# First FFN trip peeled out of the runtime loops, with the "is there an earlier chunk" tests gathered into one helper used by PE, ACT, DVE and Pool

A Trainium2 kernel in raw Bass, reviewed for correctness before it was run.

## The reference

~~~python
import numpy as np
import jax
import jax.numpy as jnp
def _softmax(x, axis=-1):
    return jax.nn.softmax(x, axis=axis)
def _gelu(x):
    return jax.nn.gelu(x, approximate=True)
def _silu(x):
    return jax.nn.silu(x)
def _sigmoid(x):
    return jax.nn.sigmoid(x)
def _layernorm(x, axis=-1, eps=1e-05):
    m = jnp.mean(x, axis=axis, keepdims=True)
    v = jnp.var(x, axis=axis, keepdims=True)
    return (x - m) / jnp.sqrt(v + eps)
def _scatter_add(tgt, idx, src, axis=0):
    return tgt.at[idx].add(src)
def _segment_sum(src, seg, n):
    return jax.ops.segment_sum(src, seg, n)
kernel_name = 'mk_flamingo_gated_d1_seqx_r8_d7b428'
def setup_inputs(seed: int=0):
    np.random.seed(seed)
    _w = jnp.asarray
    def _rec_inputs():
        import jax
        import jax.numpy as jnp
        _rk = jax.random.key(seed)
        x = -0.0003929 + 0.9999 * jax.random.normal(jax.random.fold_in(_rk, 1), (64, 64, 128), jnp.float32)
        _lenS = 64 - jax.random.randint(jax.random.fold_in(_rk, 7), (64,), 0, max(1, 64 // 4) + 1, jnp.int32)
        _lenS2 = 64 - jax.random.randint(jax.random.fold_in(_rk, 8), (64,), 0, max(1, 64 // 4) + 1, jnp.int32)
        _ctx_1024P = jax.random.normal(jax.random.fold_in(_rk, 11), (64, 16, 128), jnp.float32)
        _ctx_1024c = jax.random.dirichlet(jax.random.fold_in(_rk, 511), 0.3 * jnp.ones((16,), jnp.float32), (64, 64))
        _ctx_1024t = jnp.einsum('bsk,bkd->bsd', _ctx_1024c, _ctx_1024P)
        _ctx_1024t = _ctx_1024t * jax.lax.rsqrt(jnp.mean(jnp.square(_ctx_1024t)) + 1e-12) * 0.953939
        ctx_1024 = 2.81802e-05 + 1.00001 * (_ctx_1024t + 0.3 * jax.random.normal(jax.random.fold_in(_rk, 611), (64, 64, 128), jnp.float32))
        _g = jax.random.normal(jax.random.fold_in(_rk, 9001), (2, 1), jnp.float32)
        _g = jnp.sign(_g) * jnp.maximum(jnp.abs(_g), 1.0) + (_g == 0) * 1.0
        g_xattn = _g[0]
        g_ffn = _g[1]
        return (x, ctx_1024, g_xattn, g_ffn)
    x, ctx_1024, g_xattn, g_ffn = _rec_inputs()
    def _L0_xattn_setup():
        import jax, jax.numpy as jnp
        import numpy as np
        B, T, D = (8, 256, 128)
        key = jax.random.key(seed)
        kq, kk, kv = jax.random.split(key, 3)
        return {'query': jax.random.normal(kq, (B, T, D), dtype=jnp.float32), 'key': jax.random.normal(kk, (B, T, D), dtype=jnp.float32), 'value': jax.random.normal(kv, (B, T, D), dtype=jnp.float32)}
    _L0_xattn_all = _L0_xattn_setup()
    _L0_xattn_in = {k: v for k, v in _L0_xattn_all.items() if k in ()}
    del _L0_xattn_all
    def _L0_ffn_setup():
        import jax, jax.numpy as jnp
        import numpy as np
        DIM = 128
        HIDDEN = 384
        SCALE = 1.0 / 127.0
        def _dequant(w_int, dtype):
            return w_int.astype(dtype) * jnp.asarray(SCALE, dtype)
        key = jax.random.key(seed)
        k_x, k_g, k_u, k_d = jax.random.split(key, 4)
        x = jax.random.normal(k_x, (4, 256, DIM), dtype=jnp.float32)
        w_gate = jax.random.randint(k_g, (HIDDEN, DIM), -127, 128, dtype=jnp.int32)
        w_up = jax.random.randint(k_u, (HIDDEN, DIM), -127, 128, dtype=jnp.int32)
        w_down = jax.random.randint(k_d, (DIM, HIDDEN), -127, 128, dtype=jnp.int32)
        return {'x': x, 'w_gate': w_gate, 'w_up': w_up, 'w_down': w_down}
    _L0_ffn_all = _L0_ffn_setup()
    _L0_ffn_in = {k: v for k, v in _L0_ffn_all.items() if k in ('w_gate', 'w_up', 'w_down')}
    del _L0_ffn_all
    return {'x': x, 'ctx_1024': ctx_1024, 'g_xattn': g_xattn, 'g_ffn': g_ffn, 'L0_ffn_w_gate': _L0_ffn_in['w_gate'], 'L0_ffn_w_up': _L0_ffn_in['w_up'], 'L0_ffn_w_down': _L0_ffn_in['w_down']}
def reference(x, ctx_1024, g_xattn, g_ffn, L0_ffn_w_gate, L0_ffn_w_up, L0_ffn_w_down):
    import jax
    import jax.numpy as jnp
    def _L0_xattn_ref(query, key, value):
        import jax, jax.numpy as jnp
        import numpy as np
        B, T, D = (8, 256, 128)
        d = query.shape[-1]
        scores = jnp.einsum('bqd,bkd->bqk', query, key) * d ** (-0.5)
        tril = jnp.tril(jnp.ones((query.shape[1], key.shape[1]), dtype=bool))
        scores = jnp.where(tril, scores, -jnp.inf)
        attn = jax.nn.softmax(scores, axis=-1)
        return jnp.einsum('bqk,bkd->bqd', attn, value)
    def _L0_ffn_ref(x, w_gate, w_up, w_down):
        import jax, jax.numpy as jnp
        import numpy as np
        DIM = 128
        HIDDEN = 384
        SCALE = 1.0 / 127.0
        def _dequant(w_int, dtype):
            return w_int.astype(dtype) * jnp.asarray(SCALE, dtype)
        wg = _dequant(w_gate, x.dtype)
        wu = _dequant(w_up, x.dtype)
        wd = _dequant(w_down, x.dtype)
        gate = jnp.einsum('bsd,hd->bsh', x, wg)
        up = jnp.einsum('bsd,hd->bsh', x, wu)
        h = jax.nn.silu(gate) * up
        return jnp.einsum('bsh,dh->bsd', h, wd)
    x = x + jnp.tanh(g_xattn[0]) * _L0_xattn_ref(_layernorm(x, axis=-1), ctx_1024, ctx_1024)
    x = x + jnp.tanh(g_ffn[0]) * _L0_ffn_ref(_layernorm(x, axis=-1), L0_ffn_w_gate, L0_ffn_w_up, L0_ffn_w_down)
    return x
_drawn_inputs = setup_inputs
def setup_inputs(seed=0):
    import zlib
    import numpy as np
    out = dict(_drawn_inputs(seed))
    spreads = {}
    factors = {}
    for name, (base, spread) in spreads.items():
        noise = np.random.default_rng([zlib.crc32(name.encode()), seed]).standard_normal(out[name].shape)
        drawn = base * np.exp(spread * noise) if base else spread * noise
        out[name] = jnp.asarray(drawn.astype(out[name].dtype))
    for name, factor in factors.items():
        out[name] = (out[name] * factor).astype(out[name].dtype)
    return out
~~~

## The kernel before

This version passed the check below.

~~~python
from contextlib import ExitStack
import concourse.bass as bass
from concourse import mybir
F32 = mybir.dt.float32
F32R = mybir.dt.float32r
BF16 = mybir.dt.bfloat16
I32 = mybir.dt.int32
ALU = mybir.AluOpType
ACT = mybir.ActivationFunctionType
AX_X = mybir.AxisListType.X
P = 128
EPS = 1e-5
WEIGHT_SCALE = 1.0 / 127.0
MASKED = -1e30
TILES = 4
ROWS = TILES * P
HID = 3
def build(nc, x, ctx, g_xattn, g_ffn, w_gate, w_up, w_down, out):
    B, S, D = x.shape
    H = w_gate.shape[0]
    assert D == P and S == P // 2 and H == HID * P and (B * S) % ROWS == 0
    CHUNKS = B * S // ROWS
    LOOP = (0, CHUNKS - 3)
    SCORE_SCALE = float(D) ** -0.5
    x_rows = x.rearrange("b s d -> (b s) d").rearrange("(c t p) d -> c p t d", t=TILES, p=P)
    out_rows = out.rearrange("b s d -> (b s) d").rearrange("(c t p) d -> c p t d", t=TILES, p=P)
    ctx_rows = ctx.rearrange("(c u gh) s d -> c u s gh d", u=2, gh=4)
    with ExitStack() as stack:
        def sb(name, shape, dt=F32):
            return stack.enter_context(nc.sbuf_tensor(name, shape, dt))
        def psum(name):
            return stack.enter_context(nc.psum_tensor(name, [P, 512], F32))
        def sem(name):
            return stack.enter_context(nc.semaphore(name))
        x_norm_in = sb("x_norm_in", [P, TILES, D])
        x_resid = sb("x_resid", [P, TILES, D])
        ctx_keys = sb("ctx_keys", [P, 4, D])
        ctx_values = sb("ctx_values", [P, 4, D])
        ident = sb("ident", [P, P])
        ident_bf = sb("ident_bf", [P, P], BF16)
        mask = sb("mask", [P, TILES, S], BF16)
        minus_half = sb("minus_half", [P, TILES])
        gates_in = sb("gates_in", [P, 2])
        gates = sb("gates", [P, 2])
        down_scale = sb("down_scale", [P, 1])
        carrier = sb("carrier", [P, 2])
        w_int = sb("w_int", [P, 3, H], I32)
        w_nat = sb("w_nat", [P, 3, H])
        wg = sb("wg", [P, H], F32R)
        wu = sb("wu", [P, H], F32R)
        wd = sb("wd", [P, HID, D])
        bn1 = sb("bn1", [P, TILES, 6])
        mom1 = sb("mom1", [P, TILES, 2])
        negmean1 = sb("negmean1", [P, TILES])
        vareps1 = sb("vareps1", [P, TILES])
        rstd1 = sb("rstd1", [P, TILES])
        xn = sb("xn", [P, TILES, D])
        xnT = sb("xnT", [P, ROWS])
        ctxT = sb("ctxT", [P, ROWS])
        rowmax = sb("rowmax", [P, TILES])
        shifted = sb("shifted", [P, TILES, S])
        probs = sb("probs", [P, TILES, S])
        rowsum = sb("rowsum", [P, TILES])
        rrec = sb("rrec", [P, TILES])
        coef = sb("coef", [P, TILES])
        probsT = sb("probsT", [P, 2 * P])
        attn = sb("attn", [P, TILES, D])
        x1 = sb("x1", [P, CHUNKS, TILES, D])
        bn2 = sb("bn2", [P, TILES, 6])
        mom2 = sb("mom2", [P, TILES, 2])
        negmean2 = sb("negmean2", [P, TILES])
        vareps2 = sb("vareps2", [P, TILES])
        rstd2 = sb("rstd2", [P, TILES])
        shift2 = sb("shift2", [P, TILES])
        x1n = sb("x1n", [P, TILES, D])
        x1T_hi = sb("x1T_hi", [P, ROWS], F32R)
        x1T_lo = sb("x1T_lo", [P, ROWS], F32R)
        tanh_g = sb("tanh_g", [P, HID, ROWS])
        gated = sb("gated", [P, HID, ROWS])
        hT = sb("hT", [P, HID, ROWS])
        ffn = sb("ffn", [P, TILES, D])
        y = sb("y", [P, TILES, D])
        ps_x = psum("ps_x")
        ps_c = psum("ps_c")
        ps_s = psum("ps_s")
        ps_v = psum("ps_v")
        ps_h = [psum(f"ps_h{i}") for i in range(3)]
        ps_d = psum("ps_d")
        w_loaded = [sem(f"w_loaded{i}") for i in range(3)]
        g_loaded = sem("g_loaded")
        xa_loaded, xb_loaded = sem("xa_loaded"), sem("xb_loaded")
        ck_loaded, cv_loaded = sem("ck_loaded"), sem("cv_loaded")
        stored = sem("stored")
        pool_setup = sem("pool_setup")
        dve_setup = sem("dve_setup")
        consts_ready = sem("consts_ready")
        gates_ready = sem("gates_ready")
        w_cast = sem("w_cast")
        wT_in_psum = sem("wT_in_psum")
        w_ready = sem("w_ready")
        bn1_done, mom1_done, ve1_done = sem("bn1_done"), sem("mom1_done"), sem("ve1_done")
        rstd1_done, xn_done = sem("rstd1_done"), sem("xn_done")
        xT_in_psum, cT_in_psum = sem("xT_in_psum"), sem("cT_in_psum")
        xT_copied, cT_copied = sem("xT_copied"), sem("cT_copied")
        scores_done, rowmax_done, shifted_done = sem("scores_done"), sem("rowmax_done"), sem("shifted_done")
        probs_done, rowsum_done, rrec_done, coef_done = sem("probs_done"), sem("rowsum_done"), sem("rrec_done"), sem("coef_done")
        pT_in_psum, pT_copied, pv_done, pv_scaled = sem("pT_in_psum"), sem("pT_copied"), sem("pv_done"), sem("pv_scaled")
        x1_done = sem("x1_done")
        bn2_done, mom2_done, ve2_done = sem("bn2_done"), sem("mom2_done"), sem("ve2_done")
        rstd2_pow, rstd2_done, x1n_done = sem("rstd2_pow"), sem("rstd2_done"), sem("x1n_done")
        x1T_in_psum, hi_done, lo_done = sem("x1T_in_psum"), sem("hi_done"), sem("lo_done")
        gate_done, up_done = sem("gate_done"), sem("up_done")
        tanh_done, gated_done, h_done = sem("tanh_done"), sem("gated_done"), sem("h_done")
        down_done, down_scaled, y_done = sem("down_done"), sem("down_scaled"), sem("y_done")
        def steps(engine, step, first=-3, loop_end=LOOP[1]):
            def active(c):
                return {n: 0 <= c + ahead < CHUNKS
                        for n, ahead in (("norm1", 3), ("attend", 2), ("norm2", 1), ("ffn", 0))}
            for c in range(first, LOOP[0]):
                step(c, active(c))
            with engine.Fori(LOOP[0], loop_end) as c:
                step(c, active(LOOP[0]))
            for c in range(loop_end, CHUNKS):
                step(c, active(c))
        block = stack.enter_context(nc.Block())
        @block.sync
        def _(sp):
            def load_xa(j):
                sp.dma_start(x_norm_in[:], x_rows[j]).then_inc(xa_loaded, 16)
            def load_xb(j):
                sp.dma_start(x_resid[:], x_rows[j]).then_inc(xb_loaded, 16)
            def load_ctx(dst, j, loaded):
                for u in range(2):
                    sp.dma_start(dst[64 * u:64 * u + 64], ctx_rows[j, u]).then_inc(loaded, 16)
            load_xa(0)
            load_ctx(ctx_keys, 0, ck_loaded)
            for n, w in enumerate((w_gate, w_up)):
                sp.dma_start(w_int[:, n, :].rearrange("p (k d) -> p k d", k=HID),
                             w.rearrange("(k p) d -> p k d", p=P)).then_inc(w_loaded[n], 16)
            sp.dma_start(w_int[:, 2, :], w_down).then_inc(w_loaded[2], 16)
            sp.dma_start(gates_in[:, 0:1], g_xattn.partition_broadcast(P)).then_inc(g_loaded, 16)
            sp.dma_start(gates_in[:, 1:2], g_ffn.partition_broadcast(P)).then_inc(g_loaded, 16)
            load_ctx(ctx_values, 0, cv_loaded)
            load_xb(0)
            sp.wait_ge(xn_done, 1)
            load_xa(1)
            def step(c, on):
                if on["norm1"] and not (isinstance(c, int) and (c + 4 >= CHUNKS or c == -3)):
                    sp.wait_ge(xn_done, c + 4)
                    load_xa(c + 4)
                if on["attend"] and not (isinstance(c, int) and c + 3 >= CHUNKS):
                    sp.wait_ge(cT_in_psum, c + 3)
                    load_ctx(ctx_keys, c + 3, ck_loaded)
                    sp.wait_ge(pv_done, c + 3)
                    load_ctx(ctx_values, c + 3, cv_loaded)
                    sp.wait_ge(x1_done, c + 3)
                    load_xb(c + 3)
                if on["ffn"]:
                    sp.wait_ge(y_done, c + 1)
                    sp.dma_start(out_rows[c], y[:]).then_inc(stored, 16)
            steps(sp, step, loop_end=CHUNKS - 4)
            sp.wait_ge(stored, 16 * CHUNKS)
        @block.tensor
        def _(pe):
            pe.wait_ge(pool_setup, 2)
            for n, bank in enumerate((ps_v, ps_h[0], ps_h[1])):
                pe.wait_ge(w_cast, n + 1)
                for k in range(HID):
                    mm = pe.transpose(bank[:, k * P:(k + 1) * P], w_nat[:, n, k * P:(k + 1) * P], ident[:])
                mm.then_inc(wT_in_psum, 1)
            def transposes_in(n):
                pe.wait_ge(xn_done, n + 1)
                if not (isinstance(n, int) and n == 0):
                    pe.wait_ge(lo_done, n - 1) if not isinstance(n, int) or n >= 2 else None
                for t in range(TILES):
                    mm = pe.transpose(ps_x[:, t * P:(t + 1) * P], xn[:, t, :], ident[:])
                mm.then_inc(xT_in_psum, 1)
                pe.wait_ge(ck_loaded, 32 * (n + 1))
                if not isinstance(n, int) or n >= 1:
                    pe.wait_ge(pT_copied, n)
                for gh in range(TILES):
                    mm = pe.transpose(ps_c[:, gh * P:(gh + 1) * P], ctx_keys[:, gh, :], ident[:])
                mm.then_inc(cT_in_psum, 1)
            def scores(n):
                if isinstance(n, int) and n == 0:
                    pe.wait_ge(consts_ready, 1)
                    pe.wait_ge(pool_setup, 4)
                else:
                    pe.wait_ge(pv_scaled, n)
                pe.matmul(ps_s[:, 0:TILES * S], ident_bf[:], mask[:].rearrange("p t s -> p (t s)"),
                          start=True, stop=False, skip_group_check=True)
                pe.wait_ge(xT_copied, n + 1)
                pe.wait_ge(cT_copied, n + 1)
                for slot in range(TILES):
                    g, u = slot // 2, slot % 2
                    for half in range(2):
                        q0 = (2 * u + g) * P + 64 * half
                        k0 = (2 * g + half) * P + 64 * u
                        mm = pe.matmul(ps_s[64 * half:64 * half + 64, slot * S:(slot + 1) * S],
                                       xnT[:, q0:q0 + 64], ctxT[:, k0:k0 + 64],
                                       start=False, stop=True, skip_group_check=True)
                mm.then_inc(scores_done, 1)
            def probs_transposes(n):
                pe.wait_ge(probs_done, n + 1)
                for g in range(2):
                    mm = pe.transpose(ps_c[:, g * P:(g + 1) * P],
                                      probs[:, 2 * g:2 * g + 2, :].rearrange("p t s -> p (t s)"), ident[:])
                mm.then_inc(pT_in_psum, 1)
            def values(n):
                pe.wait_ge(pT_copied, n + 1)
                pe.wait_ge(cv_loaded, 32 * (n + 1))
                pe.matmul(ps_v[:, 256:258], ident_bf[:], ident_bf[:, 0:2], start=True, stop=True)
                for g in range(2):
                    for half in range(2):
                        for u in range(2):
                            dst = (ps_v[:, g * P:(g + 1) * P], ps_s[:, 256 + g * P:256 + (g + 1) * P])[u]
                            mm = pe.matmul(dst[64 * half:64 * half + 64, :],
                                           probsT[64 * u:64 * u + 64, g * P + 64 * half:g * P + 64 * half + 64],
                                           ctx_values[64 * u:64 * u + 64, 2 * g + half, :], start=True, stop=True)
                mm.then_inc(pv_done, 1)
            def transposes_mid(m):
                pe.wait_ge(x1n_done, m + 1)
                for t in range(TILES):
                    mm = pe.transpose(ps_x[:, t * P:(t + 1) * P], x1n[:, t, :], ident[:])
                mm.then_inc(x1T_in_psum, 1)
            def gate_up(c, k):
                if k == 0:
                    pe.wait_ge(lo_done, c + 1)
                else:
                    pe.wait_ge(h_done, HID * c + k - 1)
                for mm_no, part in enumerate((x1T_hi, x1T_lo)):
                    mm = pe.matmul(ps_h[2 * k % 3][:], wg[:, k * P:(k + 1) * P], part[:],
                                   start=mm_no == 0, stop=mm_no == 1)
                mm.then_inc(gate_done, 1)
                pe.wait_ge(gated_done, HID * c + k)
                for mm_no, part in enumerate((x1T_hi, x1T_lo)):
                    mm = pe.matmul(ps_h[(2 * k + 1) % 3][:], wu[:, k * P:(k + 1) * P], part[:],
                                   start=mm_no == 0, stop=mm_no == 1)
                mm.then_inc(up_done, 1)
            def down(c, k):
                pe.wait_ge(h_done, HID * c + k + 1)
                if k == 0:
                    pe.wait_ge(down_scaled, c)
                for t in range(TILES):
                    mm = pe.matmul(ps_d[:, t * P:(t + 1) * P], hT[:, k, t * P:(t + 1) * P], wd[:, k, :],
                                   start=(k == 0 and t == 0), stop=(k == HID - 1), skip_group_check=True)
                if k == HID - 1:
                    mm.then_inc(down_done, 1)
            def step(c, on):
                if on["ffn"] and isinstance(c, int) or not isinstance(c, int):
                    pass
                if on["attend"]:
                    transposes_in(c + 2)
                if on["ffn"]:
                    gate_up(c, 0)
                if on["attend"]:
                    scores(c + 2)
                if on["ffn"]:
                    gate_up(c, 1)
                    down(c, 0)
                if on["attend"]:
                    probs_transposes(c + 2)
                if on["ffn"]:
                    gate_up(c, 2)
                if on["attend"]:
                    values(c + 2)
                if on["ffn"]:
                    down(c, 1)
                if on["norm2"]:
                    transposes_mid(c + 1)
                if on["ffn"]:
                    down(c, 2)
            for c in range(-3, 0):
                if c == -1:
                    pe.wait_ge(w_ready, 3)
                step(c, dict(norm1=True, attend=c >= -2, norm2=c >= -1, ffn=False))
            with pe.Fori(*LOOP) as c:
                step(c, dict(attend=True, norm2=True, ffn=True))
            for c in range(LOOP[1], CHUNKS):
                step(c, dict(attend=c + 2 < CHUNKS, norm2=c + 1 < CHUNKS, ffn=True))
        @block.scalar
        def _(act):
            act.wait_ge(g_loaded, 32)
            act.activation(gates[:], gates_in[:], ACT.Tanh).then_inc(gates_ready, 1)
            act.wait_ge(gates_ready, 1)
            act.mul(down_scale[:], gates[:, 1:2], 0.5 * WEIGHT_SCALE ** 3).then_inc(gates_ready, 1)
            def copies_in(n):
                act.wait_ge(xT_in_psum, n + 1)
                if not isinstance(n, int) or n >= 1:
                    act.wait_ge(scores_done, n)
                act.copy(xnT[:], ps_x[:]).then_inc(xT_copied, 1)
                act.wait_ge(cT_in_psum, n + 1)
                act.copy(ctxT[:], ps_c[:]).then_inc(cT_copied, 1)
            def exponentials(n):
                act.wait_ge(shifted_done, n + 1)
                if not isinstance(n, int) or n >= 1:
                    act.wait_ge(pT_in_psum, n)
                    act.wait_ge(rowsum_done, n)
                act.activation(probs[:], shifted[:], ACT.Exp, scale=SCORE_SCALE).then_inc(probs_done, 1)
            def copy_probsT(n):
                act.wait_ge(pT_in_psum, n + 1)
                if not isinstance(n, int) or n >= 1:
                    act.wait_ge(pv_done, n)
                act.copy(probsT[:], ps_c[:, 0:2 * P]).then_inc(pT_copied, 1)
            def scale_values(n):
                act.wait_ge(pv_done, n + 1)
                act.wait_ge(coef_done, n + 1)
                if not isinstance(n, int) or n >= 1:
                    act.wait_ge(x1_done, n)
                for slot in range(TILES):
                    g, u = slot // 2, slot % 2
                    src = (ps_v[:, g * P:(g + 1) * P], ps_s[:, 256 + g * P:256 + (g + 1) * P])[u]
                    op = act.activation(attn[:, 2 * u + g, :], src, ACT.Copy, scale=coef[:, slot:slot + 1])
                op.then_inc(pv_scaled, 1)
            def normalise2(m):
                act.wait_ge(rstd2_done, m + 1)
                if not isinstance(m, int) or m >= 1:
                    act.wait_ge(x1T_in_psum, m)
                for t in range(TILES):
                    op = act.activation(x1n[:, t, :], x1[:, m, t, :], ACT.Identity,
                                        scale=rstd2[:, t:t + 1], bias=shift2[:, t:t + 1])
                op.then_inc(x1n_done, 1)
            def high_part(m):
                act.wait_ge(x1T_in_psum, m + 1)
                if not isinstance(m, int) or m >= 1:
                    act.wait_ge(up_done, HID * m)
                act.copy(x1T_hi[:], ps_x[:]).then_inc(hi_done, 1)
            def tanh_gate(c, k):
                act.wait_ge(gate_done, HID * c + k + 1)
                act.activation(tanh_g[:, k, :], ps_h[2 * k % 3][:], ACT.Tanh,
                               scale=0.5 * WEIGHT_SCALE).then_inc(tanh_done, 1)
            def scale_down(c):
                act.wait_ge(down_done, c + 1)
                act.wait_ge(y_done, c)
                act.activation(ffn[:].rearrange("p t d -> p (t d)"), ps_d[:], ACT.Copy,
                               scale=down_scale[:, 0:1]).then_inc(down_scaled, 1)
            def step(c, on):
                if on["attend"]:
                    copies_in(c + 2)
                if on["ffn"]:
                    tanh_gate(c, 0)
                if on["attend"]:
                    exponentials(c + 2)
                if on["ffn"]:
                    tanh_gate(c, 1)
                if on["attend"]:
                    copy_probsT(c + 2)
                if on["ffn"]:
                    tanh_gate(c, 2)
                if on["norm2"]:
                    normalise2(c + 1)
                if on["attend"]:
                    scale_values(c + 2)
                if on["norm2"]:
                    high_part(c + 1)
                if on["ffn"]:
                    scale_down(c)
            act.wait_ge(gates_ready, 2)
            steps(act, step)
        @block.vector
        def _(dve):
            def stats(src, bn, mom, negmean, vareps, bn_done, mom_done, ve_done, j):
                for t in range(TILES):
                    op = dve.bn_stats(bn[:, t, :], src(t))
                op.then_inc(bn_done, 1)
                dve.wait_ge(bn_done, j + 1)
                dve.memset(carrier[:, 0:1], 0.0)
                for t in range(TILES):
                    op = dve.bn_aggr(mom[:, t, :], bn[:, t, :])
                op.then_inc(mom_done, 1)
                dve.wait_ge(mom_done, j + 1)
                dve.tensor_scalar(negmean[:], mom[:, :, 0], -1.0, None, ALU.mult)
                dve.tensor_scalar(vareps[:], mom[:, :, 1], EPS, None, ALU.add).then_inc(ve_done, 1)
            def stats1(j):
                dve.wait_ge(xa_loaded, 16 * (j + 1))
                if not isinstance(j, int) or j >= 1:
                    dve.wait_ge(xn_done, j)
                stats(lambda t: x_norm_in[:, t, :], bn1, mom1, negmean1, vareps1, bn1_done, mom1_done, ve1_done, j)
            def stats2(m):
                dve.wait_ge(x1_done, m + 1)
                if not isinstance(m, int) or m >= 1:
                    dve.wait_ge(rstd2_done, m)
                stats(lambda t: x1[:, m, t, :], bn2, mom2, negmean2, vareps2, bn2_done, mom2_done, ve2_done, m)
            def softmax_shift(n):
                dve.wait_ge(scores_done, n + 1)
                sc = ps_s[:, 0:TILES * S].rearrange("p (t s) -> p t s", t=TILES)
                dve.reduce_max(rowmax[:], sc, AX_X).then_inc(rowmax_done, 1)
                dve.wait_ge(rowmax_done, n + 1)
                if not isinstance(n, int) or n >= 1:
                    dve.wait_ge(probs_done, n)
                dve.tensor_tensor(shifted[:], sc, rowmax[:].unsqueeze(2).to_broadcast([P, TILES, S]),
                                  ALU.subtract).then_inc(shifted_done, 1)
            def softmax_sum(n):
                dve.wait_ge(probs_done, n + 1)
                dve.reduce_sum(rowsum[:], probs[:], AX_X).then_inc(rowsum_done, 1)
                dve.wait_ge(rowsum_done, n + 1)
                dve.reciprocal(rrec[:], rowsum[:]).then_inc(rrec_done, 1)
                dve.wait_ge(rrec_done, n + 1)
                if not isinstance(n, int) or n >= 1:
                    dve.wait_ge(pv_scaled, n)
                if isinstance(n, int) and n == 0:
                    dve.wait_ge(gates_ready, 1)
                dve.tensor_scalar(coef[:], rrec[:], gates[:, 0:1], None, ALU.mult).then_inc(coef_done, 1)
            def low_part(m):
                dve.wait_ge(hi_done, m + 1)
                dve.tensor_tensor(x1T_lo[:], ps_x[:], x1T_hi[:].bitcast(F32), ALU.subtract).then_inc(lo_done, 1)
            def gate_times(c, k):
                dve.wait_ge(tanh_done, HID * c + k + 1)
                dve.scalar_tensor_tensor(out=gated[:, k, :], in0=tanh_g[:, k, :], scalar=1.0,
                                         in1=ps_h[2 * k % 3][:], op0=ALU.add, op1=ALU.mult).then_inc(gated_done, 1)
            def up_times(c, k):
                dve.wait_ge(up_done, HID * c + k + 1)
                dve.wait_ge(gated_done, HID * c + k + 1)
                if k == 0:
                    dve.wait_ge(down_done, c)
                dve.tensor_tensor(hT[:, k, :], gated[:, k, :], ps_h[(2 * k + 1) % 3][:],
                                  ALU.mult).then_inc(h_done, 1)
            def step(c, on):
                if on["norm2"]:
                    stats2(c + 1)
                if on["ffn"]:
                    gate_times(c, 0)
                    up_times(c, 0)
                if on["attend"]:
                    softmax_shift(c + 2)
                if on["norm1"]:
                    stats1(c + 3)
                if on["ffn"]:
                    gate_times(c, 1)
                    up_times(c, 1)
                if on["attend"]:
                    softmax_sum(c + 2)
                if on["ffn"]:
                    gate_times(c, 2)
                    up_times(c, 2)
                if on["norm2"]:
                    low_part(c + 1)
            dve.wait_ge(pool_setup, 2)
            dve.tensor_copy(ident_bf[:], ident[:]).then_inc(consts_ready, 1)
            step(-3, dict(norm1=True, attend=False, norm2=False, ffn=False))
            for n in range(3):
                dve.wait_ge(w_loaded[n], 16)
                dve.tensor_copy(w_nat[:, n, :], w_int[:, n, :]).then_inc(w_cast, 1)
            for n, (dst, bank) in enumerate(((wg[:], ps_v), (wu[:], ps_h[0]),
                                             (wd[:].rearrange("p k d -> p (k d)"), ps_h[1]))):
                dve.wait_ge(wT_in_psum, n + 1)
                dve.tensor_copy(dst, bank[:, 0:H]).then_inc(w_ready, 1)
            for c in range(-2, 0):
                step(c, dict(norm1=True, attend=True, norm2=c >= -1, ffn=False))
            with dve.Fori(*LOOP) as c:
                step(c, dict(norm1=True, attend=True, norm2=True, ffn=True))
            for c in range(LOOP[1], CHUNKS):
                step(c, dict(norm1=False, attend=c + 2 < CHUNKS, norm2=c + 1 < CHUNKS, ffn=True))
        @block.gpsimd
        def _(pool):
            pool.memset(ident[:], 0.0)
            pool.memset(minus_half[:], -0.5)
            pool.memset(mask[:], 0.0).then_inc(pool_setup, 1)
            pool.wait_ge(pool_setup, 1)
            pool.affine_select(out=ident[:], in_=ident[:], compare_op=ALU.not_equal, fill=1.0, base=0,
                               pattern=[[-1, P]], channel_multiplier=1).then_inc(pool_setup, 1)
            for half in range(2):
                pool.wait_ge(pool_setup, 2 + half)
                part = mask[64 * half:64 * half + 64]
                pool.affine_select(out=part, in_=part, compare_op=ALU.is_ge, fill=MASKED, base=0,
                                   pattern=[[0, TILES], [-1, S]], channel_multiplier=1).then_inc(pool_setup, 1)
            pool.wait_ge(pool_setup, 4)
            def norm1(j):
                if not isinstance(j, int) or j >= 1:
                    pool.wait_ge(xT_in_psum, j)
                pool.wait_ge(ve1_done, j + 1)
                pool.tensor_tensor(rstd1[:], vareps1[:], minus_half[:], ALU.pow).then_inc(rstd1_done, 1)
                pool.wait_ge(rstd1_done, j + 1)
                pool.tensor_tensor(carrier[:, 1:2], minus_half[:, 0:1], minus_half[:, 0:1], ALU.mult)
                for t in range(TILES):
                    op = pool.tensor_scalar(xn[:, t, :], x_norm_in[:, t, :], negmean1[:, t:t + 1],
                                            rstd1[:, t:t + 1], ALU.add, ALU.mult)
                op.then_inc(xn_done, 1)
            def add_attention(n):
                pool.wait_ge(pv_scaled, n + 1)
                pool.wait_ge(xb_loaded, 16 * (n + 1))
                pool.tensor_tensor(x1[:, n], attn[:], x_resid[:], ALU.add).then_inc(x1_done, 1)
            def rstd_of_x1(m):
                pool.wait_ge(ve2_done, m + 1)
                if not isinstance(m, int) or m >= 1:
                    pool.wait_ge(x1n_done, m)
                pool.tensor_tensor(rstd2[:], vareps2[:], minus_half[:], ALU.pow).then_inc(rstd2_pow, 1)
                pool.wait_ge(rstd2_pow, m + 1)
                pool.tensor_tensor(shift2[:], rstd2[:], negmean2[:], ALU.mult).then_inc(rstd2_done, 1)
            def add_ffn(c):
                pool.wait_ge(down_scaled, c + 1)
                if not isinstance(c, int) or c >= 1:
                    pool.wait_ge(stored, 16 * c)
                pool.tensor_tensor(y[:], ffn[:], x1[:, c], ALU.add).then_inc(y_done, 1)
            def step(c, on):
                if on["norm2"]:
                    rstd_of_x1(c + 1)
                if on["norm1"]:
                    norm1(c + 3)
                if on["attend"]:
                    add_attention(c + 2)
                if on["ffn"]:
                    add_ffn(c)
            steps(pool, step)
_INS = ["x", "ctx_1024", "g_xattn", "g_ffn", "L0_ffn_w_gate", "L0_ffn_w_up", "L0_ffn_w_down"]
def kernel(**inputs):
    import numpy as _np
    import concourse.bacc as _bacc
    from concourse import mybir as _mybir
    from concourse.bass_utils import run_bass_kernel_spmd as _run
    nc = _bacc.Bacc("TRN2", target_bir_lowering=False, num_devices=1)
    arrays, args = {}, []
    for name in _INS:
        a = _np.ascontiguousarray(inputs[name])
        arrays[f"in_{name}"] = a
        args.append(nc.dram_tensor(f"in_{name}", a.shape, _mybir.dt.from_np(a.dtype), kind="ExternalInput").ap())
    shape = arrays["in_x"].shape
    out = nc.dram_tensor("out_y", shape, _mybir.dt.float32, kind="ExternalOutput").ap()
    build(nc, *args, out)
    r = _run(nc, [arrays], core_ids=[0])
    return r.results[0]["out_y"]
~~~

## The change

The pipelined kernel's runtime loop now starts at chunk 1 instead of chunk 0, so the first chunk with an FFN stage is emitted as straight-line code on every engine. A helper, `has_previous`, replaces the scattered `not isinstance(n, int) or n >= 1` tests. It also drops waits for a count of zero, which no earlier chunk needs to satisfy. Every wait inside the loop then refers to a chunk that really came before, and the steady-state schedule is unchanged.

~~~diff
--- before.py
+++ after.py
@@ -19,9 +19,9 @@
     B, S, D = x.shape
     H = w_gate.shape[0]
     assert D == P and S == P // 2 and H == HID * P and (B * S) % ROWS == 0
     CHUNKS = B * S // ROWS
-    LOOP = (0, CHUNKS - 3)
+    LOOP = (1, CHUNKS - 3)
     SCORE_SCALE = float(D) ** -0.5
     x_rows = x.rearrange("b s d -> (b s) d").rearrange("(c t p) d -> c p t d", t=TILES, p=P)
     out_rows = out.rearrange("b s d -> (b s) d").rearrange("(c t p) d -> c p t d", t=TILES, p=P)
     ctx_rows = ctx.rearrange("(c u gh) s d -> c u s gh d", u=2, gh=4)
@@ -111,8 +111,10 @@
         x1T_in_psum, hi_done, lo_done = sem("x1T_in_psum"), sem("hi_done"), sem("lo_done")
         gate_done, up_done = sem("gate_done"), sem("up_done")
         tanh_done, gated_done, h_done = sem("tanh_done"), sem("gated_done"), sem("h_done")
         down_done, down_scaled, y_done = sem("down_done"), sem("down_scaled"), sem("y_done")
+        def has_previous(j):
+            return not isinstance(j, int) or j >= 1
         def steps(engine, step, first=-3, loop_end=LOOP[1]):
             def active(c):
                 return {n: 0 <= c + ahead < CHUNKS
                         for n, ahead in (("norm1", 3), ("attend", 2), ("norm2", 1), ("ffn", 0))}
@@ -169,15 +171,15 @@
                     mm = pe.transpose(bank[:, k * P:(k + 1) * P], w_nat[:, n, k * P:(k + 1) * P], ident[:])
                 mm.then_inc(wT_in_psum, 1)
             def transposes_in(n):
                 pe.wait_ge(xn_done, n + 1)
-                if not (isinstance(n, int) and n == 0):
-                    pe.wait_ge(lo_done, n - 1) if not isinstance(n, int) or n >= 2 else None
+                if has_previous(n) and has_previous(n - 1):
+                    pe.wait_ge(lo_done, n - 1)
                 for t in range(TILES):
                     mm = pe.transpose(ps_x[:, t * P:(t + 1) * P], xn[:, t, :], ident[:])
                 mm.then_inc(xT_in_psum, 1)
                 pe.wait_ge(ck_loaded, 32 * (n + 1))
-                if not isinstance(n, int) or n >= 1:
+                if has_previous(n):
                     pe.wait_ge(pT_copied, n)
                 for gh in range(TILES):
                     mm = pe.transpose(ps_c[:, gh * P:(gh + 1) * P], ctx_keys[:, gh, :], ident[:])
                 mm.then_inc(cT_in_psum, 1)
@@ -225,31 +227,30 @@
                 mm.then_inc(x1T_in_psum, 1)
             def gate_up(c, k):
                 if k == 0:
                     pe.wait_ge(lo_done, c + 1)
-                else:
+                elif has_previous(HID * c + k - 1):
                     pe.wait_ge(h_done, HID * c + k - 1)
                 for mm_no, part in enumerate((x1T_hi, x1T_lo)):
                     mm = pe.matmul(ps_h[2 * k % 3][:], wg[:, k * P:(k + 1) * P], part[:],
                                    start=mm_no == 0, stop=mm_no == 1)
                 mm.then_inc(gate_done, 1)
-                pe.wait_ge(gated_done, HID * c + k)
+                if has_previous(HID * c + k):
+                    pe.wait_ge(gated_done, HID * c + k)
                 for mm_no, part in enumerate((x1T_hi, x1T_lo)):
                     mm = pe.matmul(ps_h[(2 * k + 1) % 3][:], wu[:, k * P:(k + 1) * P], part[:],
                                    start=mm_no == 0, stop=mm_no == 1)
                 mm.then_inc(up_done, 1)
             def down(c, k):
                 pe.wait_ge(h_done, HID * c + k + 1)
-                if k == 0:
+                if k == 0 and has_previous(c):
                     pe.wait_ge(down_scaled, c)
                 for t in range(TILES):
                     mm = pe.matmul(ps_d[:, t * P:(t + 1) * P], hT[:, k, t * P:(t + 1) * P], wd[:, k, :],
                                    start=(k == 0 and t == 0), stop=(k == HID - 1), skip_group_check=True)
                 if k == HID - 1:
                     mm.then_inc(down_done, 1)
             def step(c, on):
-                if on["ffn"] and isinstance(c, int) or not isinstance(c, int):
-                    pass
                 if on["attend"]:
                     transposes_in(c + 2)
                 if on["ffn"]:
                     gate_up(c, 0)
@@ -269,12 +270,12 @@
                 if on["norm2"]:
                     transposes_mid(c + 1)
                 if on["ffn"]:
                     down(c, 2)
-            for c in range(-3, 0):
+            for c in range(-3, LOOP[0]):
                 if c == -1:
                     pe.wait_ge(w_ready, 3)
-                step(c, dict(norm1=True, attend=c >= -2, norm2=c >= -1, ffn=False))
+                step(c, dict(norm1=True, attend=c >= -2, norm2=c >= -1, ffn=c >= 0))
             with pe.Fori(*LOOP) as c:
                 step(c, dict(attend=True, norm2=True, ffn=True))
             for c in range(LOOP[1], CHUNKS):
                 step(c, dict(attend=c + 2 < CHUNKS, norm2=c + 1 < CHUNKS, ffn=True))
@@ -285,54 +286,55 @@
             act.wait_ge(gates_ready, 1)
             act.mul(down_scale[:], gates[:, 1:2], 0.5 * WEIGHT_SCALE ** 3).then_inc(gates_ready, 1)
             def copies_in(n):
                 act.wait_ge(xT_in_psum, n + 1)
-                if not isinstance(n, int) or n >= 1:
+                if has_previous(n):
                     act.wait_ge(scores_done, n)
                 act.copy(xnT[:], ps_x[:]).then_inc(xT_copied, 1)
                 act.wait_ge(cT_in_psum, n + 1)
                 act.copy(ctxT[:], ps_c[:]).then_inc(cT_copied, 1)
             def exponentials(n):
                 act.wait_ge(shifted_done, n + 1)
-                if not isinstance(n, int) or n >= 1:
+                if has_previous(n):
                     act.wait_ge(pT_in_psum, n)
                     act.wait_ge(rowsum_done, n)
                 act.activation(probs[:], shifted[:], ACT.Exp, scale=SCORE_SCALE).then_inc(probs_done, 1)
             def copy_probsT(n):
                 act.wait_ge(pT_in_psum, n + 1)
-                if not isinstance(n, int) or n >= 1:
+                if has_previous(n):
                     act.wait_ge(pv_done, n)
                 act.copy(probsT[:], ps_c[:, 0:2 * P]).then_inc(pT_copied, 1)
             def scale_values(n):
                 act.wait_ge(pv_done, n + 1)
                 act.wait_ge(coef_done, n + 1)
-                if not isinstance(n, int) or n >= 1:
+                if has_previous(n):
                     act.wait_ge(x1_done, n)
                 for slot in range(TILES):
                     g, u = slot // 2, slot % 2
                     src = (ps_v[:, g * P:(g + 1) * P], ps_s[:, 256 + g * P:256 + (g + 1) * P])[u]
                     op = act.activation(attn[:, 2 * u + g, :], src, ACT.Copy, scale=coef[:, slot:slot + 1])
                 op.then_inc(pv_scaled, 1)
             def normalise2(m):
                 act.wait_ge(rstd2_done, m + 1)
-                if not isinstance(m, int) or m >= 1:
+                if has_previous(m):
                     act.wait_ge(x1T_in_psum, m)
                 for t in range(TILES):
                     op = act.activation(x1n[:, t, :], x1[:, m, t, :], ACT.Identity,
                                         scale=rstd2[:, t:t + 1], bias=shift2[:, t:t + 1])
                 op.then_inc(x1n_done, 1)
             def high_part(m):
                 act.wait_ge(x1T_in_psum, m + 1)
-                if not isinstance(m, int) or m >= 1:
+                if has_previous(m):
                     act.wait_ge(up_done, HID * m)
                 act.copy(x1T_hi[:], ps_x[:]).then_inc(hi_done, 1)
             def tanh_gate(c, k):
                 act.wait_ge(gate_done, HID * c + k + 1)
                 act.activation(tanh_g[:, k, :], ps_h[2 * k % 3][:], ACT.Tanh,
                                scale=0.5 * WEIGHT_SCALE).then_inc(tanh_done, 1)
             def scale_down(c):
                 act.wait_ge(down_done, c + 1)
-                act.wait_ge(y_done, c)
+                if has_previous(c):
+                    act.wait_ge(y_done, c)
                 act.activation(ffn[:].rearrange("p t d -> p (t d)"), ps_d[:], ACT.Copy,
                                scale=down_scale[:, 0:1]).then_inc(down_scaled, 1)
             def step(c, on):
                 if on["attend"]:
@@ -372,22 +374,22 @@
                 dve.tensor_scalar(negmean[:], mom[:, :, 0], -1.0, None, ALU.mult)
                 dve.tensor_scalar(vareps[:], mom[:, :, 1], EPS, None, ALU.add).then_inc(ve_done, 1)
             def stats1(j):
                 dve.wait_ge(xa_loaded, 16 * (j + 1))
-                if not isinstance(j, int) or j >= 1:
+                if has_previous(j):
                     dve.wait_ge(xn_done, j)
                 stats(lambda t: x_norm_in[:, t, :], bn1, mom1, negmean1, vareps1, bn1_done, mom1_done, ve1_done, j)
             def stats2(m):
                 dve.wait_ge(x1_done, m + 1)
-                if not isinstance(m, int) or m >= 1:
+                if has_previous(m):
                     dve.wait_ge(rstd2_done, m)
                 stats(lambda t: x1[:, m, t, :], bn2, mom2, negmean2, vareps2, bn2_done, mom2_done, ve2_done, m)
             def softmax_shift(n):
                 dve.wait_ge(scores_done, n + 1)
                 sc = ps_s[:, 0:TILES * S].rearrange("p (t s) -> p t s", t=TILES)
                 dve.reduce_max(rowmax[:], sc, AX_X).then_inc(rowmax_done, 1)
                 dve.wait_ge(rowmax_done, n + 1)
-                if not isinstance(n, int) or n >= 1:
+                if has_previous(n):
                     dve.wait_ge(probs_done, n)
                 dve.tensor_tensor(shifted[:], sc, rowmax[:].unsqueeze(2).to_broadcast([P, TILES, S]),
                                   ALU.subtract).then_inc(shifted_done, 1)
             def softmax_sum(n):
@@ -395,9 +397,9 @@
                 dve.reduce_sum(rowsum[:], probs[:], AX_X).then_inc(rowsum_done, 1)
                 dve.wait_ge(rowsum_done, n + 1)
                 dve.reciprocal(rrec[:], rowsum[:]).then_inc(rrec_done, 1)
                 dve.wait_ge(rrec_done, n + 1)
-                if not isinstance(n, int) or n >= 1:
+                if has_previous(n):
                     dve.wait_ge(pv_scaled, n)
                 if isinstance(n, int) and n == 0:
                     dve.wait_ge(gates_ready, 1)
                 dve.tensor_scalar(coef[:], rrec[:], gates[:, 0:1], None, ALU.mult).then_inc(coef_done, 1)
@@ -410,9 +412,9 @@
                                          in1=ps_h[2 * k % 3][:], op0=ALU.add, op1=ALU.mult).then_inc(gated_done, 1)
             def up_times(c, k):
                 dve.wait_ge(up_done, HID * c + k + 1)
                 dve.wait_ge(gated_done, HID * c + k + 1)
-                if k == 0:
+                if k == 0 and has_previous(c):
                     dve.wait_ge(down_done, c)
                 dve.tensor_tensor(hT[:, k, :], gated[:, k, :], ps_h[(2 * k + 1) % 3][:],
                                   ALU.mult).then_inc(h_done, 1)
             def step(c, on):
@@ -444,10 +446,10 @@
             for n, (dst, bank) in enumerate(((wg[:], ps_v), (wu[:], ps_h[0]),
                                              (wd[:].rearrange("p k d -> p (k d)"), ps_h[1]))):
                 dve.wait_ge(wT_in_psum, n + 1)
                 dve.tensor_copy(dst, bank[:, 0:H]).then_inc(w_ready, 1)
-            for c in range(-2, 0):
-                step(c, dict(norm1=True, attend=True, norm2=c >= -1, ffn=False))
+            for c in range(-2, LOOP[0]):
+                step(c, dict(norm1=True, attend=True, norm2=c >= -1, ffn=c >= 0))
             with dve.Fori(*LOOP) as c:
                 step(c, dict(norm1=True, attend=True, norm2=True, ffn=True))
             for c in range(LOOP[1], CHUNKS):
                 step(c, dict(norm1=False, attend=c + 2 < CHUNKS, norm2=c + 1 < CHUNKS, ffn=True))
@@ -465,9 +467,9 @@
                 pool.affine_select(out=part, in_=part, compare_op=ALU.is_ge, fill=MASKED, base=0,
                                    pattern=[[0, TILES], [-1, S]], channel_multiplier=1).then_inc(pool_setup, 1)
             pool.wait_ge(pool_setup, 4)
             def norm1(j):
-                if not isinstance(j, int) or j >= 1:
+                if has_previous(j):
                     pool.wait_ge(xT_in_psum, j)
                 pool.wait_ge(ve1_done, j + 1)
                 pool.tensor_tensor(rstd1[:], vareps1[:], minus_half[:], ALU.pow).then_inc(rstd1_done, 1)
                 pool.wait_ge(rstd1_done, j + 1)
@@ -481,16 +483,16 @@
                 pool.wait_ge(xb_loaded, 16 * (n + 1))
                 pool.tensor_tensor(x1[:, n], attn[:], x_resid[:], ALU.add).then_inc(x1_done, 1)
             def rstd_of_x1(m):
                 pool.wait_ge(ve2_done, m + 1)
-                if not isinstance(m, int) or m >= 1:
+                if has_previous(m):
                     pool.wait_ge(x1n_done, m)
                 pool.tensor_tensor(rstd2[:], vareps2[:], minus_half[:], ALU.pow).then_inc(rstd2_pow, 1)
                 pool.wait_ge(rstd2_pow, m + 1)
                 pool.tensor_tensor(shift2[:], rstd2[:], negmean2[:], ALU.mult).then_inc(rstd2_done, 1)
             def add_ffn(c):
                 pool.wait_ge(down_scaled, c + 1)
-                if not isinstance(c, int) or c >= 1:
+                if has_previous(c):
                     pool.wait_ge(stored, 16 * c)
                 pool.tensor_tensor(y[:], ffn[:], x1[:, c], ALU.add).then_inc(y_done, 1)
             def step(c, on):
                 if on["norm2"]:
~~~

## The check

The check is the build for the chip, then a run in the instruction-level simulator with its race detector on. The run must end, and the outputs must be finite and agree with the reference within bounds. The ways it can end:

A. it passes
B. a data race: two accesses to the same memory (SBUF, PSUM or DRAM) that nothing orders, a PSUM bank conflict among them
C. a semaphore race: a wait that different increments can meet, or an increment or clear that is not ordered with a wait and can change what the wait sees
D. deadlock or hang: instructions wait on each other for ever, whether the build finds the cycle, the simulator stops, or the run times out
E. NaN or inf turns up in an output or on the way
F. wrong values: finite, but they differ from the reference by more than the check allows
G. a read of memory that was never written or still holds another tile's data, or an access out of bounds
H. the build refuses the kernel: no space, an operand or instruction that the hardware rules do not allow, or a check of the builder such as low-precision accumulation
I. the chip stops the program with an error

## The review, before the run

**Trip coverage.** `CHUNKS` = 64·64/512 = 8, so `LOOP` = (1, 5).
- ACT and Pool use `steps`: static c = -3..0, loop 1..4, static 5..7. `active(LOOP[0])` is now `active(1)`, which is true for all four stages. At c = 4, `c + 3` = 7 is still a valid chunk.
- SP passes `loop_end=CHUNKS - 4`: static -3..0, loop 1..3, static 4..7. Inside its loop `load_xa(c + 4)` reaches chunks 5..7 and `load_ctx` chunks 4..6. The static c = 0 step loads xa 4 and ctx 3; static c = 4 loads ctx 7.
- PE has `for c in range(-3, LOOP[0])` and DVE has `for c in range(-2, LOOP[0])`, both with `ffn=c >= 0`. Chunk 0's FFN is emitted once on each engine. PE's `wait_ge(w_ready, 3)` at c == -1 still precedes it.

No engine skips or repeats a step, so every semaphore receives the same total as before.

**Dropped waits.** This is the place deserving least trust, because a wrong test here would remove real ordering. Each removed wait at c = 0 was for zero:
- `gate_up(0, 1)`: `HID * c + k - 1` = 0, dropped. `gate_up(0, 2)` gives 1 and keeps `wait_ge(h_done, 1)`, which protects `ps_h[1]` from being overwritten before `up_times(0, 0)` reads it.
- `gated_done`: k = 0 gives 0, dropped. k = 1 and 2 keep 1 and 2, protecting `ps_h[0]` and `ps_h[2]`.
- `down(0, 0)` on `down_scaled`, `scale_down(0)` on `y_done`, `up_times(0, 0)` on `down_done` and `add_ffn(0)` on `stored` all had target 0.

With a loop register the argument is not an `int`, so `has_previous` is true and every loop wait remains. In `transposes_in`, `has_previous(n) and has_previous(n - 1)` means n ≥ 2 for integers, exactly the old condition. At c = 0, n = 2 and it waits for `lo_done` ≥ 1.

**PSUM banks at the new static boundary.**
- `ps_h[0]` and `ps_h[1]` last held weight transposes; `w_ready` ≥ 3 covers their DVE reads. `ps_h[2]` is first used by `gate_up(0, 1)`.
- In later chunks, bank 0 is reused by `gate_up(c, 0)` after `lo_done` c+1, which DVE issues after all of chunk c-1. Bank 1 waits on `gated_done` 3c, and bank 2 on `h_done` 3c.
- `ps_x`: `low_part(c)` raises `lo_done` to c+1 = n-1 before `transposes_in(c + 2)`. `scores` waits for `xT_copied` before `transposes_mid` overwrites the bank.
- `ps_c`: guarded by `pT_copied` and `cT_copied`. `ps_s` and `ps_v`: guarded by `pv_scaled`.
- `ps_d`: guarded by `down_scaled` from c = 1; no earlier user exists.

**SBUF reuse.**
- `x1T_hi` at m = 1 still waits for `up_done` ≥ 3, so all chunk-0 gate and up matmuls are finished. `x1T_lo` follows `hi_done`.
- `tanh_g`, `gated` and `hT` have no previous chunk at c = 0.
- `y` and `ffn`: `stored` ≥ 16 and `y_done` ≥ 1 start at c = 1, where they belong.
- `rstd2`, `shift2` and `negmean2` at m = 1 still wait for `x1n_done` and `rstd2_done` ≥ 1.
- Same-engine read-after-write pairs (bn to aggr, pow to shift, rowsum to reciprocal) keep their own semaphores, so nothing relied on a loop edge.

**Deadlock.** Removing trivial waits cannot create a cycle. At c = 0, SP's `xn_done` ≥ 4 needs xa chunk 3, loaded at c = -1, and `xT_in_psum` 3 from PE's same step. This is the old order.

**Semaphore races.** No DMA semaphore gains a second load in flight beyond the pair that its wait counts. `stored` is sequential through `y_done`.

**Build and numerics.** Static-index forms of the FFN instructions already exist in the tail c = 5..7, so c = 0 uses no new operand form. `has_previous` is defined before the engine blocks that call it. Arithmetic, dtypes and layouts are untouched.

Chances: A 95%, B 1.5%, C 0.5%, D 1%, E 0.3%, F 0.5%, G 0.3%, H 0.7%, I 0.2%.

Forecast: A

## The result

The version passed the check.

## Which parts matter

Each of these was run through the same check:

- the change without its part at lines 229 to 251 (from `else:`) of the kernel before: passed the check
- the change without its part at lines 308 to 334 (from `if not isinstance(n, int) or n >= 1:`) of the kernel before: passed the check

## Why

**Every engine still runs every chunk once.** `CHUNKS` is 8, so `LOOP` is (1, 5). ACT and Pool go through `steps` as -3..0, 1..4, 5..7. SP passes `loop_end=CHUNKS - 4` and splits at 4 instead. PE and DVE carry hand-written prologues, and both were moved along: `for c in range(-3, LOOP[0])` and `for c in range(-2, LOOP[0])`, with `ffn=c >= 0`. Increments and waits are absolute counts and nothing clears a semaphore at a loop edge, so moving chunk 0 from the loop to straight-line code changes no total.

One slip that would matter is leaving one prologue behind (not run). Suppose PE kept `range(-3, 0)`:
- Pool in step 0 reaches `norm1(3)`, which waits for `xT_in_psum` ≥ 3. That count comes from `transposes_in(2)`, which belongs to PE's step 0.
- PE, having skipped that step, starts step 1 with `transposes_in(3)` and waits for `xn_done` ≥ 4. That count comes from the end of Pool's `norm1(3)`.
- Each would wait for the other for ever.

**The dropped waits had target zero.** `has_previous` returns false only for an integer below 1. At chunk 0 this drops:
- `h_done` in `gate_up(0, 1)`;
- `gated_done` in `gate_up(0, 0)`;
- `down_scaled`, `y_done`, `down_done` and, in `add_ffn(0)`, `stored`.

A wait for a count of at least zero holds nothing back. The version before met the same zero targets in its first loop trip and passed.

Two runs bear on this directly:
- With the part at lines 229 to 251 left out, the static chunk 0 again waits for zero on `h_done`, `gated_done` and `down_scaled`. It passed.
- With the part at lines 308 to 334 left out, `scale_down(0)` waits for `y_done` ≥ 0, and three ACT tests return to their long spelling. It passed.

So those guards are not what makes the kernel correct, and a literal wait for zero on those four semaphores is accepted.

**The waits that carry order remain.** `pe.wait_ge(gated_done, HID * c + k)` with c = 0, k = 1 asks for 1. It keeps the up matmul off `ps_h[0]` until `gate_times(0, 0)` has read the bank. That read also follows the ACT read, through `tanh_done`. A helper written with `j > 1` would lose this wait. Between PE's write to `ps_h[0]` in `gate_up(0, 0)` and the rewrite in `gate_up(0, 1)` nothing else waits for that DVE read, so the two accesses would race (not run).

**Other boundary places.** `transposes_in(2)`, in PE's step 0, still waits for `lo_done` ≥ 1, since `has_previous(n) and has_previous(n - 1)` means n ≥ 2 for integers. `high_part(1)` waits for `up_done` ≥ 3, so the chunk-0 matmuls have finished with `x1T_hi`. The weight transposes in `ps_h[0]` and `ps_h[1]` are covered by `pe.wait_ge(w_ready, 3)`.

**Not settled.** No run left out the moved `LOOP`, the PE or DVE prologue, or the remaining uses of `has_previous`. No timing is shown, so whether the peeled trip gains anything is open.

## On a chip

The pass shows ordering and values in the simulator only. The Trainium skill's page "PSUM — Partial Sum Buffer" says the hardware does not arbitrate when two engines touch one bank and quadrant together, so on a chip the shared `ps_h` banks rest on the semaphores in the code, and no chip run is shown.

## The review in hindsight

The review was right. Two steps decided it. "Trip coverage" counted -3..0, 1..4, 5..7 and SP's different split, and "Dropped waits" worked each target out at c = 0 and found only zeros. The runs with parts left out agree with the second step: the versions with four of those zero waits put back, three in one and one in the other, passed.

The review checked the moved prologues and was right about them, and it called the dropped waits the place deserving least trust. The two hand-written prologues on PE and DVE are at least as sensitive, because they do not go through `steps` and must be moved by hand.

One detail is overstated. The review says `gate_up(0, 2)` "keeps `wait_ge(h_done, 1)`, which protects `ps_h[1]`". PE has already waited for that count in `down(0, 0)`, which the step issues before it with `probs_transposes(2)` between, so this wait is redundant. The waits that stand alone are `gated_done` ≥ 1 before the rewrite of `ps_h[0]` and `gated_done` ≥ 2 before that of `ps_h[2]`. Neither point affects the forecast.

## What to carry to other kernels

When the start of a runtime loop is moved in a kernel with several engines, list each engine's static prologue, loop and tail with real numbers, including the engines that do not use the shared driver. For every wait put behind a new condition, compute its target where the condition is false: a target of zero orders nothing, and here the versions with some zero waits put back passed as well. Then check that the first nonzero target survives the condition, since that one may be all that orders the reuse of a bank.
